# Attention phase: score matmuls and position adds run one tile further ahead, four score buffers, and swapped engines for the two halves of the transposed probabilities

A Trainium2 kernel in raw Bass, reviewed for correctness before it was run.

## The reference

~~~python
import numpy as np
import jax
import jax.numpy as jnp
def _softmax(x, axis=-1):
    return jax.nn.softmax(x, axis=axis)
def _gelu(x):
    return jax.nn.gelu(x, approximate=True)
def _silu(x):
    return jax.nn.silu(x)
def _sigmoid(x):
    return jax.nn.sigmoid(x)
def _layernorm(x, axis=-1, eps=1e-05):
    m = jnp.mean(x, axis=axis, keepdims=True)
    v = jnp.var(x, axis=axis, keepdims=True)
    return (x - m) / jnp.sqrt(v + eps)
def _scatter_add(tgt, idx, src, axis=0):
    return tgt.at[idx].add(src)
def _segment_sum(src, seg, n):
    return jax.ops.segment_sum(src, seg, n)
kernel_name = 'mk_seq_preln_d1_jaxref_r4_521079'
def setup_inputs(seed: int=0):
    np.random.seed(seed)
    _w = jnp.asarray
    def _L0_attn_setup():
        import jax, jax.numpy as jnp
        import numpy as np
        import math
        HIDDEN = 256
        HEADS = 16
        HEAD_DIM = HIDDEN // HEADS
        MAX_POS = 512
        BATCH = 2
        SEQ = 512
        key = jax.random.key(seed)
        ks = jax.random.split(key, 8)
        s = 0.02
        return {'hidden_states': jax.random.normal(ks[0], (BATCH, SEQ, HIDDEN), jnp.float32), 'Wq': jax.random.normal(ks[1], (HIDDEN, HIDDEN), jnp.float32) * s, 'bq': jnp.zeros((HIDDEN,), jnp.float32), 'Wk': jax.random.normal(ks[2], (HIDDEN, HIDDEN), jnp.float32) * s, 'bk': jnp.zeros((HIDDEN,), jnp.float32), 'Wv': jax.random.normal(ks[3], (HIDDEN, HIDDEN), jnp.float32) * s, 'bv': jnp.zeros((HIDDEN,), jnp.float32), 'dist_emb': jax.random.normal(ks[4], (2 * MAX_POS - 1, HEAD_DIM), jnp.float32) * s}
    _L0_attn_in = _L0_attn_setup()
    def _L0_ffn_setup():
        import jax, jax.numpy as jnp
        import numpy as np
        TOP_K = 2
        key = jax.random.key(seed)
        ks = jax.random.split(key, 7)
        B, L, D, H, E, S = (2, 512, 256, 128, 16, 512)
        s = lambda fan_in: (1.0 / np.sqrt(fan_in)).astype(np.float32)
        return {'x': jax.random.normal(ks[0], (B, L, D), jnp.float32), 'gate_w': jax.random.normal(ks[1], (E, D), jnp.float32) * s(D), 'w1': jax.random.normal(ks[2], (E, H, D), jnp.float32) * s(D), 'w2': jax.random.normal(ks[3], (E, D, H), jnp.float32) * s(H), 'sfc1': jax.random.normal(ks[4], (S, D), jnp.float32) * s(D), 'sfc2': jax.random.normal(ks[5], (S, D), jnp.float32) * s(D), 'sfc3': jax.random.normal(ks[6], (D, S), jnp.float32) * s(S)}
    _L0_ffn_in = _L0_ffn_setup()
    _d = {'L0_attn_hidden_states': _L0_attn_in['hidden_states'], 'L0_attn_Wq': _L0_attn_in['Wq'], 'L0_attn_bq': _L0_attn_in['bq'], 'L0_attn_Wk': _L0_attn_in['Wk'], 'L0_attn_bk': _L0_attn_in['bk'], 'L0_attn_Wv': _L0_attn_in['Wv'], 'L0_attn_bv': _L0_attn_in['bv'], 'L0_attn_dist_emb': _L0_attn_in['dist_emb'], 'L0_ffn_gate_w': _L0_ffn_in['gate_w'], 'L0_ffn_w1': _L0_ffn_in['w1'], 'L0_ffn_w2': _L0_ffn_in['w2'], 'L0_ffn_sfc1': _L0_ffn_in['sfc1'], 'L0_ffn_sfc2': _L0_ffn_in['sfc2'], 'L0_ffn_sfc3': _L0_ffn_in['sfc3']}
    _x0 = _d['L0_attn_hidden_states']
    _d['L0_attn_hidden_states'] = jax.random.normal(jax.random.fold_in(jax.random.key(seed), 1), (8, 1024, 256), dtype=_x0.dtype)
    del _x0
    return _d
def reference(L0_attn_hidden_states, L0_attn_Wq, L0_attn_bq, L0_attn_Wk, L0_attn_bk, L0_attn_Wv, L0_attn_bv, L0_attn_dist_emb, L0_ffn_gate_w, L0_ffn_w1, L0_ffn_w2, L0_ffn_sfc1, L0_ffn_sfc2, L0_ffn_sfc3):
    def _L0_attn_ref(hidden_states, Wq, bq, Wk, bk, Wv, bv, dist_emb):
        import jax, jax.numpy as jnp
        import numpy as np
        import math
        HIDDEN = 256
        HEADS = 16
        HEAD_DIM = HIDDEN // HEADS
        MAX_POS = 512
        BATCH = 2
        SEQ = 512
        B, S, H = hidden_states.shape
        q = (hidden_states @ Wq.T + bq).reshape(B, S, HEADS, HEAD_DIM)
        k = (hidden_states @ Wk.T + bk).reshape(B, S, HEADS, HEAD_DIM)
        v = (hidden_states @ Wv.T + bv).reshape(B, S, HEADS, HEAD_DIM)
        scores = jnp.einsum('bqhd,bkhd->bhqk', q, k) / math.sqrt(HEAD_DIM)
        pos_q = jnp.arange(S)
        distance = pos_q[:, None] - pos_q[None, :]
        pos_emb = dist_emb[MAX_POS - 1 + distance]
        scores = scores + jnp.einsum('bqhd,qkd->bhqk', q, pos_emb)
        scores = scores + jnp.einsum('bkhd,qkd->bhqk', k, pos_emb)
        probs = jax.nn.softmax(scores, axis=-1)
        ctx = jnp.einsum('bhqk,bkhd->bqhd', probs, v)
        return ctx.reshape(B, S, H)
    def _L0_ffn_ref(x, gate_w, w1, w2, sfc1, sfc2, sfc3):
        import jax, jax.numpy as jnp
        import numpy as np
        TOP_K = 2
        B, L, D = x.shape
        E = gate_w.shape[0]
        shared = jnp.einsum('bls,ds->bld', jax.nn.silu(jnp.einsum('bld,sd->bls', x, sfc1)) * jnp.einsum('bld,sd->bls', x, sfc2), sfc3)
        logits = jnp.einsum('bld,ed->ble', x, gate_w)
        top_w, top_idx = jax.lax.top_k(logits, TOP_K)
        top_w = jax.nn.softmax(top_w, axis=-1)
        xf = x.reshape(-1, D)
        T = xf.shape[0]
        idx = top_idx.reshape(T, TOP_K)
        wk = top_w.reshape(T, TOP_K)
        dispatch = jnp.zeros((T, E), xf.dtype).at[jnp.arange(T)[:, None], idx].add(wk)
        h = jax.nn.silu(jnp.einsum('td,ehd->teh', xf, w1))
        moe = jnp.einsum('teh,te,edh->td', h, dispatch, w2)
        return moe.reshape(B, L, D) + shared
    x = L0_attn_hidden_states
    x = x + _L0_attn_ref(_layernorm(x, axis=-1), L0_attn_Wq, L0_attn_bq, L0_attn_Wk, L0_attn_bk, L0_attn_Wv, L0_attn_bv, L0_attn_dist_emb)
    x = x + _L0_ffn_ref(_layernorm(x, axis=-1), L0_ffn_gate_w, L0_ffn_w1, L0_ffn_w2, L0_ffn_sfc1, L0_ffn_sfc2, L0_ffn_sfc3)
    return x
_drawn_inputs = setup_inputs
def setup_inputs(seed=0):
    import zlib
    import numpy as np
    out = dict(_drawn_inputs(seed))
    spreads = {'L0_attn_bq': (0.0, 0.8), 'L0_attn_bk': (0.0, 0.8), 'L0_attn_bv': (0.0, 0.1)}
    factors = {'L0_attn_Wq': 3.877, 'L0_attn_Wk': 3.768, 'L0_attn_dist_emb': 8.0}
    for name, (base, spread) in spreads.items():
        noise = np.random.default_rng([zlib.crc32(name.encode()), seed]).standard_normal(out[name].shape)
        drawn = base * np.exp(spread * noise) if base else spread * noise
        out[name] = jnp.asarray(drawn.astype(out[name].dtype))
    for name, factor in factors.items():
        out[name] = (out[name] * factor).astype(out[name].dtype)
    return out
~~~

## The kernel before

This version passed the check below.

Parts that the change does not touch are left out, as marked.

~~~python
from contextlib import ExitStack
import numpy as np
import concourse.bass as bass
from concourse import mybir
from concourse.alu_op_type import AluOpType as ALU
FP32 = mybir.dt.float32
BF16 = mybir.dt.bfloat16
U32 = mybir.dt.uint32
ACT = mybir.ActivationFunctionType
AXIS = mybir.AxisListType
P = 128
B, S, D = 8, 1024, 256
H, DH = 16, 16
BH = B * H
E, F = 16, 128
SH = 512
MAX_POS = 512
TABLE = 2 * S
EPS = 1e-5
DC = D // P
TOK = 512
TT = TOK // P
GROUPS = B * S // TOK
KT = S // P
PART_A = (0, 0, 1, 1, 0, 2)
PART_B = (0, 1, 0, 1, 2, 0)
ROWS = len(PART_A) * DH
HQ = 64
WIN = HQ + P - 1
def wait_count(engine, semaphore, count):
    if not (isinstance(count, int) and count <= 0):
        engine.wait_ge(semaphore, count)
def wait_apart(engine, semaphore, count, passed):
    wait_count(engine, semaphore, count)
    if not isinstance(count, int):
        engine.sem_inc(passed, 1)
def _bank_pair(ctx, nc, name):
    return ctx.enter_context(nc.psum_tensor(name, [P, 2, 512], FP32))
def project(nc, io, scratch):
    with ExitStack() as ctx:
        def sb(name, shape, dt=FP32):
            return ctx.enter_context(nc.sbuf_tensor(name, shape, dt))
        def sem(name):
            return ctx.enter_context(nc.semaphore(name))
# ... lines 45 to 62 left out
        psT = ctx.enter_context(nc.psum_tensor("p_psT", [P, DC, TOK], FP32))
        psQK = ctx.enter_context(nc.psum_tensor("psQK", [P, 4, TOK], FP32))
        psV = ctx.enter_context(nc.psum_tensor("psV", [P, TT, D], FP32))
# ... lines 66 to 75 left out
        STORES = 3 * len(PART_A) + 1
        with nc.Block() as block:
            @block.sync
            def _(sp):
# ... lines 80 to 100 left out
                def store(b, par):
# ... lines 102 to 106 left out
                    sp.wait_ge(part3, g + 1)
                    for rows, pattern, first in (("q_a", PART_A, 0), ("k_a", PART_A, 2), ("k_b", PART_B, 2)):
                        for i, part in enumerate(pattern):
                            dst = scratch[rows][i, bass.ds(b * H, H), :, par * TOK:(par + 1) * TOK]
                            sp.dma_start(dst.rearrange("(half h) d s -> (h d) half s", half=2),
                                         parts[:, par, part, first:first + 2, :]).then_inc(stored[par], 16)
                load_x(0, 0)
                load_x(0, 1)
# ... lines 115 to 138 left out
            def _(dve):
# ... lines 140 to 142 left out
                nc.vector.tensor_copy(table[:, 1, end:TABLE], table[:, 1, end - 1:end].to_broadcast([DH, TABLE - end])).then_inc(table_step, 1)
                first = S - MAX_POS
                nc.vector.tensor_copy(table[:, 0, 0:first], table[:, 0, first:first + 1].to_broadcast([DH, first])).then_inc(table_step, 1)
                nc.vector.memset(table[:, 0, TABLE - 1:TABLE], 0.0).then_inc(table_step, 1)
                dve.wait_ge(table_step, 3)
# ... lines 148 to 186 left out
            def _(pe):
                pe.wait_ge(weights_in, 7 * 16)
                with pe.Fori(0, B) as b:
                    for par in range(2):
# ... lines 191 to 198 left out
                        for slot in range(4):
                            w, half = (wq, wk)[slot // 2], slot % 2
                            for c in range(DC):
                                ins = nc.tensor.matmul(psQK[:, slot, :], w[:, c, half * P:(half + 1) * P], xT[:, par, c, :],
                                                       start=c == 0, stop=c == DC - 1)
                            ins.then_inc(qk_psum, 1)
# ... lines 205 to 210 left out
            @block.scalar
            def _(act):
                act.wait_ge(weights_in, 7 * 16)
                act.wait_ge(bias_set, 1)
                with act.Fori(0, B) as b:
                    for par in range(2):
                        g = b * 2 + par
                        act.wait_ge(xT_psum, g + 1)
                        nc.scalar.activation(xT[:, par], psT[:, :, :], ACT.Copy).then_inc(xT_ready, 1)
                        act.wait_ge(rest1, g)
                        for slot in range(4):
                            bias, scale = ((bias_q, 1.0), (bias_k4, -0.25))[slot // 2]
                            act.wait_ge(qk_psum, g * 4 + slot + 1)
                            nc.scalar.activation(qk32[:, slot * TOK:(slot + 1) * TOK], psQK[:, slot, :], ACT.Identity,
                                                 bias=bias[:, slot % 2:slot % 2 + 1], scale=scale).then_inc(qk32_ready, 1)
                        act.wait_ge(qk32_ready, g * 4 + 4)
                        act.wait_ge(stored[par], b * STORES * 16)
                        nc.scalar.activation(parts[:, par, 0].rearrange("p a t -> p (a t)"), qk32[:, :], ACT.Copy).then_inc(part1, 1)
def position(nc, scratch):
    PER_BLOCK = 4
    QQ = S // (HQ * PER_BLOCK)
    BLOCKS = QQ * KT
    STEPS = 8
    QS, KS = HQ // STEPS, P // STEPS
    PARTS = 4
    PQ = HQ // PARTS
    GROUPS6 = len(PART_A)
    with ExitStack() as ctx:
        def sb(name, shape, dt=FP32):
            return ctx.enter_context(nc.sbuf_tensor(name, shape, dt))
        def sem(name):
            return ctx.enter_context(nc.semaphore(name))
        queries = [sb(f"queries{h}", [ROWS, BH, HQ], BF16) for h in range(PER_BLOCK)]
        keys = sb("keys", [ROWS, BH, P], BF16)
        falling = [sb(f"falling{i}", [ROWS, WIN], BF16) for i in range(2)]
        rising = [sb(f"rising{i}", [ROWS, WIN], BF16) for i in range(2)]
# ... lines 247 to 256 left out
        with nc.Block() as block:
            @block.sync
            def _(sp):
                def load_queries(qq, h):
                    for g in range(GROUPS6):
                        first = (qq * PER_BLOCK + h) * HQ
                        sp.dma_start(queries[h][g * DH:(g + 1) * DH, :, :],
                                     scratch["q_a"][g, :, :, first:first + HQ].rearrange("h d s -> d h s")).then_inc(queries_in[h], 16)
                def load_keys(kt):
                    for g in range(GROUPS6):
# ... lines 267 to 271 left out
                def load_rising(qq, kt, h):
                    sp.dma_start(rising[h % 2][:, :], scratch["tables"][1, :, bass.ds((S - P + (qq * PER_BLOCK + h) * HQ) - kt * P, WIN)]
                                 ).then_inc(rising_in[h % 2], 16)
                def block_of(qq, kt, nxt, last=False):
                    for h in range(PER_BLOCK):
                        m = (kt + qq * KT) * PER_BLOCK + h
                        wait_apart(sp, q_terms, (m + 2) * STEPS, sp_passed)
                        load_falling(*((qq, kt) if h < 1 else nxt), (h + 3) % PER_BLOCK)
                        if h == PER_BLOCK - 1 and not last:
                            wait_apart(sp, k_terms, (m + 1) * STEPS, sp_passed)
                            load_keys(nxt[1])
                        wait_apart(sp, k_added, (m + 1) * STEPS, sp_passed)
                        for part in range(PARTS):
                            first = qq * PER_BLOCK * HQ + h * HQ + part * PQ
                            sp.dma_start(scratch["z"][first // (S // 2)][:, first % (S // 2):first % (S // 2) + PQ, bass.ds(kt * P, P)],
                                         z[h % 2][:, part * PQ:(part + 1) * PQ, :]).then_inc(z_out[h % 2][part], 16)
                        load_rising(*((qq, kt) if h < 2 else nxt), (h + 2) % PER_BLOCK)
# ... lines 289 to 300 left out
                for qq in range(QQ):
                    with sp.Fori(0, KT - 1) as kt:
                        block_of(qq, kt, (qq, kt + 1))
                    block_of(qq, KT - 1, (qq + 1, 0) if qq < QQ - 1 else (0, 0), last=qq == QQ - 1)
                for i in range(2):
                    for part in range(PARTS):
# ... lines 307 to 310 left out
            def _(pe):
                def query_terms(m, h, step):
                    wait_count(pe, q_copied, m * STEPS + step - 1)
                    for i in range(QS):
                        q = step * QS + i
                        ins = nc.tensor.matmul(q_ps[step % 2][:, i // 4, (i % 4) * P:(i % 4 + 1) * P], queries[h][:, :, q],
                                               falling[h % 2][:, HQ - 1 - q:HQ - 1 - q + P], start=True, stop=True)
                    ins.then_inc(q_terms, 1)
                def key_terms(m, h, step):
                    pe.wait_ge(k_added, m * STEPS + max(step - 1, 0))
                    for i in range(KS):
                        k = step * KS + i
                        ins = nc.tensor.matmul(k_ps[step % 2][:, i // 8, (i % 8) * HQ:(i % 8 + 1) * HQ], keys[:, :, k],
                                               rising[h % 2][:, P - 1 - k:P - 1 - k + HQ], start=True, stop=True)
                    ins.then_inc(k_terms, 1)
                pe.wait_ge(queries_in[0], GROUPS6 * 16)
                pe.wait_ge(falling_in[0], 16)
                for step in range(STEPS):
                    query_terms(0, 0, step)
                with pe.Fori(0, BLOCKS) as n:
                    pe.wait_ge(keys_in, (n + 1) * GROUPS6 * 16)
                    for h in range(PER_BLOCK):
                        m = n * PER_BLOCK + h
                        pe.wait_ge(rising_in[h % 2], (n * 2 + h // 2 + 1) * 16)
                        pe.wait_ge(falling_in[(h + 1) % 2], (n * 2 + (h + 1) // 2 + 1) * 16)
                        quarter = n // KT if h < PER_BLOCK - 1 else ((n + 1) % BLOCKS) // KT
                        pe.wait_ge(queries_in[(h + 1) % PER_BLOCK], (quarter + 1) * GROUPS6 * 16)
                        for step in range(STEPS):
                            query_terms(m + 1, (h + 1) % PER_BLOCK, step)
                            key_terms(m, h, step)
            @block.scalar
            def _(act):
                def copy(m, h, step):
                    act.wait_ge(q_terms, m * STEPS + step + 1)
                    nc.scalar.activation(z[h % 2][:, step * QS:(step + 1) * QS, :],
                                         q_ps[step % 2][:, :, :].rearrange("p a (q k) -> p (a q) k", k=P), ACT.Copy).then_inc(q_copied, 1)
                for step in range(STEPS):
                    copy(0, 0, step)
                with act.Fori(0, BLOCKS) as n:
                    for h in range(PER_BLOCK):
                        for step in range(STEPS):
                            if step % (STEPS // PARTS) == 0:
                                act.wait_ge(z_out[(h + 1) % 2][step // (STEPS // PARTS)], (n * 2 + (h + 1) // 2) * 16)
                            copy(n * PER_BLOCK + h + 1, (h + 1) % PER_BLOCK, step)
            @block.vector
            def _(dve):
                with dve.Fori(0, BLOCKS) as n:
                    for h in range(PER_BLOCK):
                        m = n * PER_BLOCK + h
                        dve.wait_ge(q_copied, (m + 1) * STEPS)
                        for step in range(STEPS):
                            dve.wait_ge(k_terms, m * STEPS + step + 1)
                            part = z[h % 2][:, :, step * KS:(step + 1) * KS].rearrange("p q k -> p k q")
                            nc.vector.tensor_tensor(part, k_ps[step % 2][:, :, :].rearrange("p a (k q) -> p (a k) q", q=HQ),
                                                    part, ALU.add).then_inc(k_added, 1)
def attend(nc, io, scratch, ctx_all):
    GT = 4
    VW = 32
    HALF = KT // 2
    ZSLOTS = 4
    with ExitStack() as ctx:
        def sb(name, shape, dt=FP32):
            return ctx.enter_context(nc.sbuf_tensor(name, shape, dt))
        def sem(name):
            return ctx.enter_context(nc.semaphore(name))
        ident = sb("a_ident", [P, P])
        q_rows = [sb(f"q_rows{i}", [ROWS, S], BF16) for i in range(2)]
        k_rows = [sb(f"k_rows{i}", [ROWS, S], BF16) for i in range(2)]
        z = [sb(f"a_z{i}", [P, S]) for i in range(ZSLOTS)]
        scores = [sb(f"scores{i}", [P, S]) for i in range(2)]
        minus_max = sb("minus_max", [P, GT])
        probs = [sb(f"probs{i}", [P, S]) for i in range(2)]
        probs_t = [sb(f"probs_t{i}", [P, KT, GT * P]) for i in range(2)]
        v_batch = sb("v_batch", [P, 2, KT, H, DH])
        v_head = [sb(f"v_head{i}", [P, KT, VW]) for i in range(2)]
        pv_sb = sb("pv_sb", [P, P])
        inv_sum = sb("inv_sum", [P, GT])
        qk_ps = [_bank_pair(ctx, nc, f"qk_ps{i}") for i in range(2)]
        pt_ps = [ctx.enter_context(nc.psum_tensor(f"pt_ps{i}", [P, HALF, P], FP32)) for i in range(2)]
        pv_ps = ctx.enter_context(nc.psum_tensor("pv_ps", [P, 512], FP32))
        back_ps = ctx.enter_context(nc.psum_tensor("back_ps", [P, 512], FP32))
        ident_in, v_in, v_head_ready, v_head_set = sem("ident_in"), sem("v_in"), sem("v_head_ready"), sem("v_head_set")
        rows_in = [sem(f"rows_in{i}") for i in range(2)]
        z_in = [sem(f"z_in{i}") for i in range(ZSLOTS)]
        dve_passed, pool_passed = sem("a_dve_passed"), sem("a_pool_passed")
        qk_done, scores_ready, exp_done = sem("qk_done"), sem("scores_ready"), sem("exp_done")
        transposed = [sem(f"transposed{i}") for i in range(2)]
        copied = [sem(f"copied{i}") for i in range(2)]
        pv_done, pv_copied, back_done, inv_ready, ctx_written = (
            sem(n) for n in ("pv_done", "pv_copied", "back_done", "inv_ready", "ctx_written"))
        with nc.Block() as block:
            @block.sync
            def _(sp):
                def load_rows(h, slot):
                    for rows, name in ((q_rows, "q_a"), (k_rows, "k_b")):
                        sp.dma_start(rows[slot][:, :], scratch[name][:, bass.ds(h, 1)].rearrange("g o d s -> (g o) d s")
                                     ).then_inc(rows_in[slot], 16)
                def load_z(h, t):
                    sp.dma_start(z[t % ZSLOTS][:, :], scratch["z"][t // HALF][bass.ds(h, 1), (t % HALF) * P:(t % HALF + 1) * P, :].rearrange(
                        "o q k -> (o q) k")).then_inc(z_in[t % ZSLOTS], 16)
                def head(h, slot, last=False):
                    if not last:
                        wait_count(sp, qk_done, h * KT)
                        load_rows(h + 1, 1 - slot)
                    for t in range(KT):
                        if not (last and t >= KT - ZSLOTS):
                            sp.wait_ge(scores_ready, h * KT + t + 1)
                            load_z(h + (t + ZSLOTS) // KT, (t + ZSLOTS) % KT)
                sp.dma_start(ident[:, :], io["ident"]).then_inc(ident_in, 16)
                load_rows(0, 0)
                for t in range(ZSLOTS):
                    load_z(0, t)
                head(0, 0)
                with sp.Fori(0, BH // 2 - 1) as i:
                    head(i * 2 + 1, 1)
                    head(i * 2 + 2, 0)
                head(BH - 1, 1, last=True)
            @block.gpsimd
            def _(pool):
                def load_v(b):
                    pool.dma_start(v_batch[:, bass.ds(b % 2, 1)].rearrange("p o t h d -> p (o t) (h d)"),
                                   scratch["v"][bass.ds(b % B, 1)].rearrange("o p t n -> (o p) t n")).then_inc(v_in, 16)
                def head_v(b, h):
                    for slot in range(2):
                        n = b * H + h
                        wait_apart(pool, pv_done, n * 2 - 1 + slot, pool_passed)
                        nc.gpsimd.tensor_copy(v_head[slot][:, :, 0:DH],
                                              v_batch[:, bass.ds(b % 2, 1), :, bass.ds(h, 1), :].rearrange("p o t i d -> p (o t i) d")
                                              ).then_inc(v_head_ready, 1)
                for slot in range(2):
                    nc.gpsimd.memset(v_head[slot][:, :, :], 0.0).then_inc(v_head_set, 1)
                pool.wait_ge(v_head_set, 2)
                for slot in range(2):
                    nc.gpsimd.memset(v_head[slot][:, :, DH:DH + 1], 1.0).then_inc(v_head_set, 1)
                pool.wait_ge(v_head_set, 4)
                load_v(0)
                pool.wait_ge(v_in, 16)
                head_v(0, 0)
                with pool.Fori(1, H) as h:
                    head_v(0, h)
                with pool.Fori(1, B) as b:
                    load_v(b)
                    wait_apart(pool, v_in, b * 16 + 16, pool_passed)
                    with pool.Fori(0, H) as h:
                        head_v(b, h)
            @block.tensor
            def _(pe):
                def scores_of(h, t, slot):
                    n = h * KT + t
                    if t == 0:
                        pe.wait_ge(rows_in[slot], (h // 2 + 1) * 32)
                    for c in range(S // 512):
                        ins = nc.tensor.matmul(qk_ps[t % 2][:, c, :], q_rows[slot][:, t * P:(t + 1) * P],
                                               k_rows[slot][:, c * 512:(c + 1) * 512], start=True, stop=True)
                    ins.then_inc(qk_done, 1)
                def transpose_probs(h, t):
                    n = h * KT + t
                    if isinstance(n, int) and n == 0:
                        pe.wait_ge(exp_done, 1)
                    for half in range(2):
                        wait_count(pe, copied[half], n)
                        for k in range(HALF):
                            kt = half * HALF + k
                            ins = nc.tensor.transpose(pt_ps[half][:, k, :], probs[t % 2][:, kt * P:(kt + 1) * P], ident[:, :])
                        ins.then_inc(transposed[half], 1)
                def products(g, slot, part):
                    if part == 0:
                        pe.wait_ge(v_head_ready, g + 1)
                    for kt in range(part * 2, part * 2 + 2):
                        for j in range(GT):
                            ins = nc.tensor.matmul(pv_ps[j * VW:(j + 1) * VW, 0:P], v_head[slot][:, kt, :],
                                                   probs_t[slot][:, kt, j * P:(j + 1) * P], start=kt == 0, stop=kt == KT - 1)
                    if part == GT - 1:
                        ins.then_inc(pv_done, 1)
                def transpose_back(g):
                    nc.tensor.transpose(back_ps[:, 0:P], pv_sb[:, :], ident[:, :]).then_inc(back_done, 1)
                def head(h, slot, first=False, last=False):
                    for t in range(KT):
                        g = h * 2 + t // GT
                        transpose_probs(h, t)
                        if t < KT - 2:
                            scores_of(h, t + 2, slot)
                        elif not last:
                            scores_of(h + 1, t + 2 - KT, 1 - slot)
                        if not (first and t < GT):
                            products(g - 1, 1 - t // GT, t % GT)
                        if not first and t % GT == 1:
                            transpose_back(g - 2)
                pe.wait_ge(ident_in, 16)
                scores_of(0, 0, 0)
                scores_of(0, 1, 0)
                head(0, 0, first=True)
                with pe.Fori(0, BH // 2 - 1) as i:
                    head(i * 2 + 1, 1)
                    head(i * 2 + 2, 0)
                head(BH - 1, 1, last=True)
                groups = BH * 2
                pe.wait_ge(pv_copied, groups - 1)
                pe.wait_ge(ctx_written, groups - 2)
                transpose_back(groups - 2)
                for half in range(2):
                    pe.wait_ge(copied[half], BH * KT)
                for part in range(GT):
                    products(groups - 1, 1, part)
                pe.wait_ge(pv_copied, groups)
                pe.wait_ge(ctx_written, groups - 1)
                transpose_back(groups - 1)
            @block.scalar
            def _(act):
                def exponentials(h, t):
                    n = h * KT + t
                    act.wait_ge(scores_ready, n + 1)
                    nc.scalar.activation(probs[t % 2][:, :], scores[t % 2][:, :], ACT.Exp, scale=-1.0,
                                         bias=minus_max[:, t % GT:t % GT + 1]).then_inc(exp_done, 1)
                def copy_half(h, t):
                    n, g = h * KT + t, h * 2 + t // GT
                    act.wait_ge(transposed[0], n + 1)
                    nc.scalar.activation(probs_t[t // GT][:, 0:HALF, (t % GT) * P:(t % GT + 1) * P], pt_ps[0][:, :, :],
                                         ACT.Copy).then_inc(copied[0], 1)
                def copy_products(g):
                    act.wait_ge(pv_done, g + 1)
                    nc.scalar.activation(pv_sb[:, :], pv_ps[:, 0:P], ACT.Copy).then_inc(pv_copied, 1)
                def head(h, first=False):
                    for t in range(KT):
                        exponentials(h, t)
                        if t % GT == 0 and not first:
                            copy_products(h * 2 + t // GT - 2)
                        if t > 0:
                            copy_half(h, t - 1)
                        elif not first:
                            copy_half(h - 1, KT - 1)
                head(0, first=True)
                with act.Fori(0, BH // 2 - 1) as i:
                    head(i * 2 + 1)
                    head(i * 2 + 2)
                head(BH - 1)
                groups = BH * 2
                copy_products(groups - 2)
                copy_half(BH - 1, KT - 1)
                copy_products(groups - 1)
            @block.vector
            def _(dve):
                def add_positions(h, t):
                    n = h * KT + t
                    dve.wait_ge(z_in[t % ZSLOTS], (h * 2 + t // ZSLOTS + 1) * 16)
                    wait_apart(dve, qk_done, n + 1, dve_passed)
                    nc.vector.tensor_tensor_reduce(
                        out=scores[t % 2][:, :], in0=qk_ps[t % 2][:, :, :].rearrange("p a k -> p (a k)"), in1=z[t % ZSLOTS][:, :],
                        scale=1.0, scalar=3.0e38, op0=ALU.add, op1=ALU.min,
                        accum_out=minus_max[:, t % GT:t % GT + 1]).then_inc(scores_ready, 1)
                def copy_half(h, t):
                    n, g = h * KT + t, h * 2 + t // GT
                    dve.wait_ge(transposed[1], n + 1)
                    nc.vector.tensor_copy(probs_t[t // GT][:, HALF:KT, (t % GT) * P:(t % GT + 1) * P], pt_ps[1][:, :, :]
                                          ).then_inc(copied[1], 1)
                def normalise(h, g, half):
                    dve.wait_ge(back_done, g + 1)
                    back = back_ps[:, 0:P].rearrange("q (j v) -> q j v", v=VW)
                    nc.vector.reciprocal(inv_sum[:, :], back[:, :, DH]).then_inc(inv_ready, 1)
                    dve.wait_ge(inv_ready, g + 1)
                    out = ctx_all[:, bass.ds(h, 1), half * GT:(half + 1) * GT, :].rearrange("p o j d -> p (o j) d")
                    nc.vector.tensor_tensor(out, back[:, :, 0:DH], inv_sum[:, :, None].to_broadcast([P, GT, DH]), ALU.mult
                                            ).then_inc(ctx_written, 1)
                def head(h, first=False):
                    for t in range(KT):
                        add_positions(h, t)
                        if t > 0:
                            copy_half(h, t - 1)
                        elif not first:
                            copy_half(h - 1, KT - 1)
                        if t % GT == 2 and not first:
                            normalise(h - 1, h * 2 + t // GT - 2, t // GT)
                head(0, first=True)
                with dve.Fori(0, BH // 2 - 1) as i:
                    head(i * 2 + 1)
                    head(i * 2 + 2)
                head(BH - 1)
                groups = BH * 2
                copy_half(BH - 1, KT - 1)
                normalise(BH - 1, groups - 2, 0)
                normalise(BH - 1, groups - 1, 1)
def mix(nc, io, ctx_all):
    SU = SH // P
    UNITS = SU + E
    with ExitStack() as ctx:
        def sb(name, shape, dt=FP32):
            return ctx.enter_context(nc.sbuf_tensor(name, shape, dt))
        def sem(name):
            return ctx.enter_context(nc.semaphore(name))
        ident = sb("m_ident", [P, P])
        ident16 = sb("m_ident16", [P, P], BF16)
        select = sb("select", [3 * E, E, P], BF16)
        iota = sb("iota", [P, TT, E])
        minus_half = sb("m_minus_half", [P, TT])
        gate = sb("gate", [P, DC, E])
        w1 = sb("w1_sb", [P, DC, E, F])
        w2 = sb("w2_sb", [P, E, D])
        sfc1, sfc2 = (sb(n, [P, DC, SH]) for n in ("sfc1_sb", "sfc2_sb"))
        sfc3 = sb("sfc3_sb", [P, SU, D])
        x_sb = sb("m_x", [P, 2, TT, D])
        x2 = sb("x2", [P, 2, TT, D])
        xn = sb("m_xn", [P, TT, D])
        stats = sb("m_stats", [P, TT, 6])
        moments = sb("m_moments", [P, TT, 2])
        var_eps = sb("m_var_eps", [P, TT])
        rstd = sb("m_rstd", [P, TT])
        xT = sb("m_xT", [P, DC, TOK])
        logits = sb("logits", [P, TT, E])
        top = sb("top", [P, TT, 8])
        top_at = sb("top_at", [P, TT, 8], U32)
        top_atf = sb("top_atf", [P, TT, 2])
        gap = sb("gap", [P, TT])
        gap_exp = sb("gap_exp", [P, TT])
        gap_exp1 = sb("gap_exp1", [P, TT])
        weight = sb("weight", [P, 2, TT])
        hit = sb("hit", [P, 2, TT, E])
        hit_w = sb("hit_w", [P, 2, TT, E])
        dispatch = sb("dispatch", [P, TT, E])
        left = sb("left", [P, 2, TT, E])
        dispatch_parts = sb("dispatch_parts", [P, TT, 3, E], BF16)
        dispatch_t = sb("dispatch_t", [3 * E, TOK], BF16)
        silu = [sb(f"silu{i}", [P, TOK]) for i in range(2)]
        hidden = [sb(f"hidden{i}", [P, TOK]) for i in range(2)]
        y_sb = sb("y_sb", [P, TT, D])
        psT = ctx.enter_context(nc.psum_tensor("m_psT", [P, DC, TOK], FP32))
        logits_ps = psT[:, 0, 0:TT * E].rearrange("p (t e) -> p t e", e=E)
        dispatch_ps = psT[0:3 * E, 1, 0:TOK // 2].bitcast(BF16)
        first_ps = [ctx.enter_context(nc.psum_tensor(f"first_ps{i}", [P, TOK], FP32)) for i in range(2)]
        second_ps = [ctx.enter_context(nc.psum_tensor(f"second_ps{i}", [P, TOK], FP32)) for i in range(2)]
        y_ps = ctx.enter_context(nc.psum_tensor("y_ps", [P, TT, D], FP32))
        weights_in, consts_set = sem("m_weights_in"), sem("m_consts_set")
        x_in = [sem("m_x_in0"), sem("m_x_in1")]
        x2_ready, stat_step, var_ready, rstd_ready, xn_ready = (
            sem(n) for n in ("x2_ready", "m_stat_step", "m_var_ready", "m_rstd_ready", "m_xn_ready"))
        xT_psum, xT_ready, logits_done, gate_step, gap_ready, gap_exp_ready = (
            sem(n) for n in ("m_xT_psum", "m_xT_ready", "logits_done", "gate_step", "gap_ready", "gap_exp_ready"))
        parts_ready, dispatch_psum, dispatch_ready = sem("parts_ready"), sem("dispatch_psum"), sem("dispatch_ready")
# ... lines 648 to 650 left out
        STAT_STEPS = 2 * TT
        GATE_STEPS = 12 + 2 * TT
# ... lines 653 to 655 left out
        with nc.Block() as block:
            @block.sync
            def _(sp):
# ... lines 659 to 667 left out
                for name, dst in loads:
                    src = io[name]
                    if name in ("gate_t", "sfc1_t", "sfc2_t", "sfc3_t"):
                        src = src.rearrange("(c p) n -> p c n", p=P)
                    elif name == "w1_t":
                        src = src.rearrange("e (c p) f -> p c e f", p=P)
                        for c in range(DC):
                            sp.dma_start(dst[:, c], src[:, c]).then_inc(weights_in, 16)
                        continue
                    elif name == "w2_t":
                        src = src.rearrange("e f d -> f e d")
                    sp.dma_start(dst, src).then_inc(weights_in, 16)
# ... lines 680 to 777 left out
            def _(pe):
                pe.wait_ge(weights_in, (len(loads) + 1) * 16)
                def unit_products(g, u):
# ... lines 781 to 792 left out
                    else:
                        ins = nc.tensor.matmul(second_ps[u % 2][:, :], select[:, u - SU, :], dispatch_t[:, :], start=True, stop=True)
                    ins.then_inc(unit_in, 1)
                def unit_output(g, u):
# ... lines 797 to 800 left out
                    for t in range(TT):
                        ins = nc.tensor.matmul(y_ps[:, t, :], hidden[u % 2][:, t * P:(t + 1) * P], w,
                                               start=u == 0 and t % 2 == 0, stop=u == UNITS - 1, skip_group_check=True)
                    ins.then_inc(unit_out, 1)
                with pe.Fori(0, GROUPS) as g:
# ... lines 806 to 829 left out
            @block.scalar
            def _(act):
                with act.Fori(0, GROUPS) as g:
                    act.wait_ge(xT_psum, g + 1)
                    act.wait_ge(unit_in, g * UNITS)
                    nc.scalar.activation(xT[:, :, :], psT[:, :, :], ACT.Copy).then_inc(xT_ready, 1)
                    act.wait_ge(gap_ready, g + 1)
                    nc.scalar.activation(gap_exp[:, :], gap[:, :], ACT.Exp).then_inc(gap_exp_ready, 1)
                    for u in range(UNITS):
                        n = g * UNITS + u
                        if u == SU:
                            act.wait_ge(dispatch_psum, g + 1)
                            nc.scalar.activation(dispatch_t[:, :], dispatch_ps, ACT.Copy).then_inc(dispatch_ready, 1)
                        act.wait_ge(unit_in, n + 1)
                        if u >= 2:
                            act.wait_ge(hidden_ready, n - 1)
                        else:
                            act.wait_ge(hidden_ready, g * UNITS)
                        nc.scalar.activation(silu[u % 2][:, :], first_ps[u % 2][:, :], ACT.Silu).then_inc(silu_ready, 1)
def build(nc, io, phases=("project", "position", "attend", "mix")):
    scratch = {
        "q_a": nc.dram_tensor("q_a", [len(PART_A), BH, DH, S], BF16).ap(),
        "k_a": nc.dram_tensor("k_a", [len(PART_A), BH, DH, S], BF16).ap(),
        "k_b": nc.dram_tensor("k_b", [len(PART_B), BH, DH, S], BF16).ap(),
        "tables": nc.dram_tensor("tables", [2, ROWS, TABLE], BF16).ap(),
        "v": nc.dram_tensor("v_all", [B, P, KT, D], FP32).ap(),
        "z": [nc.dram_tensor(f"z_all{i}", [BH, S // 2, S], FP32).ap() for i in range(2)],
# ... lines 857 to 859 left out
    with nc.sbuf_tensor("ctx_all", [P, BH, KT, DH], FP32) as ctx_all:
        attend(nc, io, scratch, ctx_all)
        mix(nc, io, ctx_all)
def kernel(L0_attn_hidden_states, L0_attn_Wq, L0_attn_bq, L0_attn_Wk, L0_attn_bk, L0_attn_Wv, L0_attn_bv,
# ... lines 864 to 881 left out
    }
    nc = bacc.Bacc("TRN2", target_bir_lowering=False, num_devices=1)
    io, in_map = {}, {}
    for name, a in arrays.items():
        a = np.ascontiguousarray(a)
        in_map[f"in_{name}"] = a
        io[name] = nc.dram_tensor(f"in_{name}", a.shape, mybir.dt.from_np(a.dtype), kind="ExternalInput").ap()
    io["out"] = nc.dram_tensor("out_x", [B, S, D], FP32, kind="ExternalOutput").ap()
# ... lines 890 to 892 left out
~~~

## The change

The change lets the attention phase overlap more. The tensor engine issues the score matmuls of tile n+2 before the transposes of tile n, and the vector engine adds positions for tile n+1 before it copies its half of tile n-1. The score buffer grows from two to four slots to hold the longer lead. ScalarE now evacuates the second transposed half and VectorE the first, so that the existing counters still protect the shared buffers.

~~~diff
--- before.py
+++ after.py
@@ -376,9 +376,9 @@
         ident = sb("a_ident", [P, P])
         q_rows = [sb(f"q_rows{i}", [ROWS, S], BF16) for i in range(2)]
         k_rows = [sb(f"k_rows{i}", [ROWS, S], BF16) for i in range(2)]
         z = [sb(f"a_z{i}", [P, S]) for i in range(ZSLOTS)]
-        scores = [sb(f"scores{i}", [P, S]) for i in range(2)]
+        scores = [sb(f"scores{i}", [P, S]) for i in range(GT)]
         minus_max = sb("minus_max", [P, GT])
         probs = [sb(f"probs{i}", [P, S]) for i in range(2)]
         probs_t = [sb(f"probs_t{i}", [P, KT, GT * P]) for i in range(2)]
         v_batch = sb("v_batch", [P, 2, KT, H, DH])
@@ -458,8 +458,10 @@
                 def scores_of(h, t, slot):
                     n = h * KT + t
                     if t == 0:
                         pe.wait_ge(rows_in[slot], (h // 2 + 1) * 32)
+                    if isinstance(n, int) and n in (2, 3):
+                        pe.wait_ge(scores_ready, n - 1)
                     for c in range(S // 512):
                         ins = nc.tensor.matmul(qk_ps[t % 2][:, c, :], q_rows[slot][:, t * P:(t + 1) * P],
                                                k_rows[slot][:, c * 512:(c + 1) * 512], start=True, stop=True)
                     ins.then_inc(qk_done, 1)
@@ -468,8 +470,9 @@
                     if isinstance(n, int) and n == 0:
                         pe.wait_ge(exp_done, 1)
                     for half in range(2):
                         wait_count(pe, copied[half], n)
+                    for half in range(2):
                         for k in range(HALF):
                             kt = half * HALF + k
                             ins = nc.tensor.transpose(pt_ps[half][:, k, :], probs[t % 2][:, kt * P:(kt + 1) * P], ident[:, :])
                         ins.then_inc(transposed[half], 1)
@@ -486,13 +489,13 @@
                     nc.tensor.transpose(back_ps[:, 0:P], pv_sb[:, :], ident[:, :]).then_inc(back_done, 1)
                 def head(h, slot, first=False, last=False):
                     for t in range(KT):
                         g = h * 2 + t // GT
-                        transpose_probs(h, t)
                         if t < KT - 2:
                             scores_of(h, t + 2, slot)
                         elif not last:
                             scores_of(h + 1, t + 2 - KT, 1 - slot)
+                        transpose_probs(h, t)
                         if not (first and t < GT):
                             products(g - 1, 1 - t // GT, t % GT)
                         if not first and t % GT == 1:
                             transpose_back(g - 2)
@@ -519,15 +522,15 @@
             def _(act):
                 def exponentials(h, t):
                     n = h * KT + t
                     act.wait_ge(scores_ready, n + 1)
-                    nc.scalar.activation(probs[t % 2][:, :], scores[t % 2][:, :], ACT.Exp, scale=-1.0,
+                    nc.scalar.activation(probs[t % 2][:, :], scores[t % GT][:, :], ACT.Exp, scale=-1.0,
                                          bias=minus_max[:, t % GT:t % GT + 1]).then_inc(exp_done, 1)
                 def copy_half(h, t):
                     n, g = h * KT + t, h * 2 + t // GT
-                    act.wait_ge(transposed[0], n + 1)
-                    nc.scalar.activation(probs_t[t // GT][:, 0:HALF, (t % GT) * P:(t % GT + 1) * P], pt_ps[0][:, :, :],
-                                         ACT.Copy).then_inc(copied[0], 1)
+                    act.wait_ge(transposed[1], n + 1)
+                    nc.scalar.activation(probs_t[t // GT][:, HALF:KT, (t % GT) * P:(t % GT + 1) * P], pt_ps[1][:, :, :],
+                                         ACT.Copy).then_inc(copied[1], 1)
                 def copy_products(g):
                     act.wait_ge(pv_done, g + 1)
                     nc.scalar.activation(pv_sb[:, :], pv_ps[:, 0:P], ACT.Copy).then_inc(pv_copied, 1)
                 def head(h, first=False):
@@ -554,38 +557,42 @@
                     n = h * KT + t
                     dve.wait_ge(z_in[t % ZSLOTS], (h * 2 + t // ZSLOTS + 1) * 16)
                     wait_apart(dve, qk_done, n + 1, dve_passed)
                     nc.vector.tensor_tensor_reduce(
-                        out=scores[t % 2][:, :], in0=qk_ps[t % 2][:, :, :].rearrange("p a k -> p (a k)"), in1=z[t % ZSLOTS][:, :],
+                        out=scores[t % GT][:, :], in0=qk_ps[t % 2][:, :, :].rearrange("p a k -> p (a k)"), in1=z[t % ZSLOTS][:, :],
                         scale=1.0, scalar=3.0e38, op0=ALU.add, op1=ALU.min,
                         accum_out=minus_max[:, t % GT:t % GT + 1]).then_inc(scores_ready, 1)
                 def copy_half(h, t):
                     n, g = h * KT + t, h * 2 + t // GT
-                    dve.wait_ge(transposed[1], n + 1)
-                    nc.vector.tensor_copy(probs_t[t // GT][:, HALF:KT, (t % GT) * P:(t % GT + 1) * P], pt_ps[1][:, :, :]
-                                          ).then_inc(copied[1], 1)
+                    dve.wait_ge(transposed[0], n + 1)
+                    nc.vector.tensor_copy(probs_t[t // GT][:, 0:HALF, (t % GT) * P:(t % GT + 1) * P], pt_ps[0][:, :, :]
+                                          ).then_inc(copied[0], 1)
                 def normalise(h, g, half):
                     dve.wait_ge(back_done, g + 1)
                     back = back_ps[:, 0:P].rearrange("q (j v) -> q j v", v=VW)
                     nc.vector.reciprocal(inv_sum[:, :], back[:, :, DH]).then_inc(inv_ready, 1)
                     dve.wait_ge(inv_ready, g + 1)
                     out = ctx_all[:, bass.ds(h, 1), half * GT:(half + 1) * GT, :].rearrange("p o j d -> p (o j) d")
                     nc.vector.tensor_tensor(out, back[:, :, 0:DH], inv_sum[:, :, None].to_broadcast([P, GT, DH]), ALU.mult
                                             ).then_inc(ctx_written, 1)
-                def head(h, first=False):
+                def head(h, first=False, last=False):
                     for t in range(KT):
-                        add_positions(h, t)
+                        if t < KT - 1:
+                            add_positions(h, t + 1)
+                        elif not last:
+                            add_positions(h + 1, 0)
                         if t > 0:
                             copy_half(h, t - 1)
                         elif not first:
                             copy_half(h - 1, KT - 1)
                         if t % GT == 2 and not first:
                             normalise(h - 1, h * 2 + t // GT - 2, t // GT)
+                add_positions(0, 0)
                 head(0, first=True)
                 with dve.Fori(0, BH // 2 - 1) as i:
                     head(i * 2 + 1)
                     head(i * 2 + 2)
-                head(BH - 1)
+                head(BH - 1, last=True)
                 groups = BH * 2
                 copy_half(BH - 1, KT - 1)
                 normalise(BH - 1, groups - 2, 0)
                 normalise(BH - 1, groups - 1, 1)
~~~

## The check

The check is the build for the chip, then a run in the instruction-level simulator with its race detector on. The run must end, and the outputs must be finite and agree with the reference within bounds. The ways it can end:

A. it passes
B. a data race: two accesses to the same memory (SBUF, PSUM or DRAM) that nothing orders, a PSUM bank conflict among them
C. a semaphore race: a wait that different increments can meet, or an increment or clear that is not ordered with a wait and can change what the wait sees
D. deadlock or hang: instructions wait on each other for ever, whether the build finds the cycle, the simulator stops, or the run times out
E. NaN or inf turns up in an output or on the way
F. wrong values: finite, but they differ from the reference by more than the check allows
G. a read of memory that was never written or still holds another tile's data, or an access out of bounds
H. the build refuses the kernel: no space, an operand or instruction that the hardware rules do not allow, or a check of the builder such as low-precision accumulation
I. the chip stops the program with an error

## The review, before the run

Tiles are numbered n = h*KT + t. The per-step orders after the change are as follows.
- PE: S(n+2), wait both `copied` >= n, T(n), products, sometimes transpose_back.
- DVE: A(n+1), copy0(n-1), sometimes normalise.
- ACT: E(n), sometimes copy_products, copy1(n-1).

**`qk_ps`, the riskiest place.** S(n+2) overwrites the pair that A(n) reads, and it now precedes the waits of T(n). The protection must come from T(n-1), which waited `copied[0]` >= n-1. That count is DVE's copy0(n-2) in step n-1, which is issued after A(n), so A(n) has finished. The chain is empty for n = 0 and 1, where `wait_count` skips or needs nothing. The new `pe.wait_ge(scores_ready, n - 1)` for tiles 2 and 3 demands counts 1 and 2, which are A(0) and A(1). Tile 4 needs A(2). T(1) waited `copied[0]` >= 1, and copy0(0) follows A(2). This holds across heads, because t = 7 issues `add_positions(h + 1, 0)` before copy0 of tile 6. The argument uses in-order completion on one engine, as the passing version did for normalise against `back_ps`.

**`probs`, two slots.** E(n) overwrites what T(n-2) reads. `scores_ready` no longer proves that T(n-2) has ended, since S(n) now precedes T(n-2) and A(n) now runs before copy0(n-2). ACT itself waits `transposed[1]` >= n-1 in copy1(n-2), and that increment sits on the last transpose of the tile, so both halves are read. The swap of halves is what closes this hazard.

**RAW on `probs`.** T(n) needs E(n). `copied[1]` >= n is copy1(n-1), issued after E(n). Both waits now stand before the first half, so the first half is covered too. Tile 0 uses `exp_done`.

**`scores` and `minus_max`, four slots.** A(n+4) runs in DVE step n+3. Step n+2 waited `transposed[0]` >= n+2, so T(n+1) had passed `copied[1]` >= n+1, which follows E(n+1). E(n) is therefore done. Two slots would not suffice; four do.

**`pt_ps`.** Each bank has one reader, and T(n) waits for copy n-1 of both halves. No bank is shared by ACT and DVE.

**`probs_t`.** The copy of tile 4g overwrites the slot of group g-2, whose products end in PE step 4g-1. T(4g) comes later in PE order. Products of group g-1 begin after both `copied` >= 4g.

**`pv_ps`, `pv_sb`, `back_ps`.** copy_products(g-2) precedes copy1(4g-1), so `copied[1]` >= 4g protects `pv_ps`. `copied[1]` >= 4g+1 gives transpose_back its `pv_sb`. normalise(g-3) in DVE step 4g-2 precedes copy0(4g), so `copied[0]` >= 4g+1 protects `back_ps`.

**z slots and row slots.** SP reloads a z slot after `scores_ready` n+1, so A(n) has read it. The longer lead still finds its load: A(n+1) needs the load that waited only for A(n-3). Rows are reloaded after `qk_done` >= h*KT, as before.

**Deadlock.** A(n+1) needs S(n+1), issued in PE step n-1 ahead of T(n-1). T(n-1) needs copies n-2, whose DVE step first runs A(n), served by S(n) in PE step n-2. At start, S(2) waits A(0), which needs only S(0) and z tile 0. S(3) waits A(1), which needs S(1). S(h+1, 0) in step t = 6 waits for rows whose load needs only counts of 8h. No cycle is found.

**Counts.** A runs once outside, eight times in head 0, 126*8 in the loop and seven in the last head: 1024. The last loop trip issues A(127, 0), and `last=True` stops the next. Each `copied` reaches 1024, as the tail requires. Each has a single incrementing engine.

**Space and build.** Scores add 8 KiB per partition. The phase totals about 163 KiB with the 64 KiB `ctx_all`, below the roughly 208 KiB usable that the Trainium skill's SBUF page gives. PSUM stays at eight banks. Consecutive register waits on PE already occur in `position`.

**Numerics.** The arithmetic is unchanged, and each engine copies its own bank to the matching `HALF` range.

Least trust: S(n+2) before T(n), whose protection is only transitive.

A 0.92, B 0.04, C 0.01, D 0.01, E 0.003, F 0.007, G 0.003, H 0.005, I 0.002
Forecast: A

## The result

The version passed the check.

## An earlier try

An earlier version of this change failed with a data race:

~~~text
PsumBankConflict: PSUM bank conflict (core 0): DVE READ(qk_ps0) and the earlier PE WRITE(qk_ps0) both use PSUM bank 0, partitions 0-31, and nothing orders them: the earlier instruction is PE instruction #25029 and engine DVE is only synchronized with PE instructions through #25026. Two engines may not access one 2048-byte PSUM bank within the same 32-partition quadrant at the same time, reads included and whether or not their bytes overlap (here partitions 0-127 on PE and 0-127 on DVE): the bank is one single-ported RAM per partition and the hardware does not arbitrate. On trn2 the NEFF runs to completion and NRT reports TRAINIUM_NC_ERROR_TYPE_PSUM_COLLISION (NRT_EXEC_COMPLETED_WITH_ERR, code 1004), a colliding read can return corrupted data and a colliding Activation or DVE write is mostly dropped; measured for every pairing of a PE write, an Activation read or write and a DVE read or write in one block, clean across quadrants and across banks. Order the two with a semaphore wait, or put them on different banks. (neuron-cc's scheduler fences such pairs, in a pass concourse does not run; Tile serializes the accesses to each PSUM bank.)
[cut]
~~~

From that version to this one:

~~~diff
--- before.py
+++ after.py
@@ -453,18 +453,20 @@
                     wait_apart(pool, v_in, b * 16 + 16, pool_passed)
                     with pool.Fori(0, H) as h:
                         head_v(b, h)
             @block.tensor
             def _(pe):
                 def scores_of(h, t, slot):
                     n = h * KT + t
                     if t == 0:
                         pe.wait_ge(rows_in[slot], (h // 2 + 1) * 32)
+                    if isinstance(n, int) and n in (2, 3):
+                        pe.wait_ge(scores_ready, n - 1)
                     for c in range(S // 512):
                         ins = nc.tensor.matmul(qk_ps[t % 2][:, c, :], q_rows[slot][:, t * P:(t + 1) * P],
                                                k_rows[slot][:, c * 512:(c + 1) * 512], start=True, stop=True)
                     ins.then_inc(qk_done, 1)
                 def transpose_probs(h, t):
                     n = h * KT + t
                     if isinstance(n, int) and n == 0:
                         pe.wait_ge(exp_done, 1)
                     for half in range(2):
~~~

## Which parts matter

Each of these was run through the same check:

- the change without its part at lines 380 to 462 (from `scores = [sb(f"scores{i}", [P, S]) for i in range(2)]`) of the kernel before: was refused by the build ("IndexError: list index out of range /   line 519, in attend: @block.scalar /   line 543, in _: head(0, first=True)")
- the change without its part at lines 527 to 558 (from `act.wait_ge(transposed[0], n + 1)`) of the kernel before: failed with a data race ("RaceCondition: Single-core race (core 0) / WRITE(scores0) without proper synchronization with prior op READ(scores0) which is Activation instruction #1129, but this WRITE is only synchronized with Activation instructions through #1128. / Prior Instruction I-4158 : ACT Activation wait:S[scores_ready]>=1 out=[dt.float32@probs0_set:[[1024, 128], [1, 1024]]] in=[dt.float32@scores0_set:[[1024, 128], [1, 1024]], dt.float32@minus_max_set:[[4, 128], [1, 1]], -1, 0] func=ActivationFunctionType.Exp  update:S[exp_done]++1")

## Why

**Notation.** S(n) is the score matmuls of tile n, A(n) the DVE position add, E(n) the ACT exponential and T(n) the transposes. copy0 and copy1 are the copies of the two halves.

**`qk_ps` at the start.** S(2) writes the pair that A(0) reads, and S(3) the pair that A(1) reads. PE now issues `scores_of(h, t + 2, slot)` before `transpose_probs(h, t)`, so S(2) follows S(0) and S(1) with no transpose wait in between. S(3) follows T(0), whose `wait_count` is skipped for n = 0.

What orders them is `pe.wait_ge(scores_ready, n - 1)` for n of 2 and 3. It demands counts 1 and 2, which are A(0) and A(1). The earlier try decides this, because it lacked only these two lines. It failed with `DVE READ(qk_ps0) and the earlier PE WRITE(qk_ps0)` on bank 0.

The instruction numbers fit. With two matmuls per tile, if #25026 ends S(0), then S(1) is #25027 and #25028, and #25029 is the first matmul of S(2).

The wait cannot lock up. In code order PE issues S(0), S(1), then the wait, then S(2). DVE's `add_positions(0, 0)`, which meets the first wait, needs only S(0) and its z tile. S(3) waits for A(1), which needs S(1), already issued.

**`qk_ps` afterwards.** S(n+2) has no wait of its own for A(n). T(n-1), which PE issues one step earlier, waited `copied[0]` >= n-1. That count comes from copy0(n-2), which DVE issues after A(n). For S(4), T(1) waits for copy0(0), and copy0(0) follows A(2). The detector accepted this.

**`scores`.** A(n) now leads by one DVE step. With two slots, A(2) would write `scores0`. It needs S(2), and S(2) itself waits only for A(0); nothing there waits for E(0).

The run without lines 527 to 558 shows this race. That part holds both the ACT half of the swap and the changed `out=scores[t % GT]` line. Its report names a read of `scores0` by the activation that waits `S[scores_ready]>=1`, which is E(0). With four slots, A(n+4) comes after copy0(n+1). That copy needed T(n+1), which waited `copied[1]` >= n+1, and that count follows E(n+1).

**`probs`.** E(n) overwrites what T(n-2) reads. Before the change, A(n) followed DVE's copy of the second half of tile n-2, so `scores_ready` proved T(n-2) had ended. Now S(n) precedes T(n-2), and A(n) precedes DVE's copy of that tile. ACT therefore copies the second half itself: `act.wait_ge(transposed[1], n + 1)` in copy1(n-2) waits for the last transpose of T(n-2). If ACT had kept the first half, its copy would prove only that the first four transposes had ended. Not run.

In the other direction, T(n) needs E(n). After tile 0, where `exp_done` proves it, only `copied[1]`, which ACT now raises, does. Both waits therefore stand in their own loop before the first transpose. If they had stayed inside the half loop, the first half would wait only for DVE's copy0(n-1), which does not imply E(n). Not run.

**What the runs do not settle.** The run without lines 380 to 462 stopped at an IndexError, because ACT indexes four slots in a list of two. It says nothing about the new wait or about ordering. The run without lines 527 to 558 mixes the swap with the slot index, and the race it reports is explained by the slot index alone. The need for the swap and for the moved waits rests on the code.

## On a chip

The steady-state protection of `qk_ps` assumes that when copy0(n-2) signals, the earlier A(n) on the same engine has finished reading; the code relies on this, and no run on a chip is shown. The Trainium skill's PSUM page says a bank collision raises an error and can corrupt a colliding read, so a wrong assumption there would matter. Whether the extra overlap makes the kernel faster rests on nothing shown.

## The review in hindsight

The review was right. The deciding step was its first: "S(n+2) overwrites the pair that A(n) reads, and it now precedes the waits of T(n)." It found that the transitive chain is empty for the first two tiles, and that the counts 1 and 2 of the new wait are A(0) and A(1). The earlier try failed at exactly that place, and the review had also named it as deserving the least trust.

One step was thin. "Two slots would not suffice; four do" gave numbers only for four. Tracing A(2) against E(0) would have shown the two-slot race that the run with a part left out reported. The claim itself was correct.

"The swap of halves is what closes this hazard" follows from the code, but no run isolates it.

## What to carry to other kernels

When a producer is moved ahead of a wait that used to cover it, trace the first trips separately from the steady state. A chain that protects every later tile can be empty for the first ones, and here two explicit waits made the difference between a race and a pass. When an engine runs one step further ahead, also recount the slots of each buffer it writes: a depth that was enough for the old lead may not cover the last reader.
